# A change to a kernel

A Trainium2 kernel in raw Bass. Each change is traced through the code before it is run; then its result is given, and at the end why.

## The inputs

From the reference program:

~~~python
kernel_name = 'mk_xattn_seq_d1_seqx_r2_4a6faf'
~~~

The reference program's inputs, by name, type and shape:

~~~text
x: float32 [2, 2048, 512]
ctx_1024: float32 [2, 77, 512]
L0_xattn_enc_in_w: float32 [1536, 512]
L0_xattn_enc_in_b: float32 [1536]
L0_xattn_enc_out_w: float32 [512, 512]
L0_xattn_enc_out_b: float32 [512]
L0_xattn_enc_ff1_w: float32 [2048, 512]
L0_xattn_enc_ff1_b: float32 [2048]
L0_xattn_enc_ff2_w: float32 [512, 2048]
L0_xattn_enc_ff2_b: float32 [512]
L0_xattn_enc_n1_s: float32 [512]
L0_xattn_enc_n1_b: float32 [512]
L0_xattn_enc_n2_s: float32 [512]
L0_xattn_enc_n2_b: float32 [512]
L0_xattn_enc_rel: float32 [256, 16]
L0_xattn_dec_sa_in_w: float32 [1536, 512]
L0_xattn_dec_sa_in_b: float32 [1536]
L0_xattn_dec_sa_out_w: float32 [512, 512]
L0_xattn_dec_sa_out_b: float32 [512]
L0_xattn_dec_ca_in_w: float32 [1536, 512]
L0_xattn_dec_ca_in_b: float32 [1536]
L0_xattn_dec_ca_out_w: float32 [512, 512]
L0_xattn_dec_ca_out_b: float32 [512]
L0_xattn_dec_ff1_w: float32 [2048, 512]
L0_xattn_dec_ff1_b: float32 [2048]
L0_xattn_dec_ff2_w: float32 [512, 2048]
L0_xattn_dec_ff2_b: float32 [512]
L0_xattn_dec_n1_s: float32 [512]
L0_xattn_dec_n1_b: float32 [512]
L0_xattn_dec_n2_s: float32 [512]
L0_xattn_dec_n2_b: float32 [512]
L0_xattn_dec_n3_s: float32 [512]
L0_xattn_dec_n3_b: float32 [512]
L0_xattn_dec_rel_self: float32 [256, 16]
L0_xattn_dec_rel_cross: float32 [256, 16]
~~~

## The kernel

This version passes the check below. Parts that the changes do not touch are left out, as marked.

~~~python
from contextlib import ExitStack
import concourse.bass as bass
from concourse import mybir
F32 = mybir.dt.float32
F32R = mybir.dt.float32r
ALU = mybir.AluOpType
ACT = mybir.ActivationFunctionType
AX_X = mybir.AxisListType.X
P = 128
B, T, S, D, H, DFF = 2, 2048, 77, 512, 16, 2048
HD = D // H
KC = D // P
FC = DFF // P
TOK = B * T
GW = 512
NG = TOK // GW
# ... lines 17 to 89 left out
class SplitWeights:
# ... lines 91 to 104 left out
    def run(self, pool):
        for n in range(len(self.jobs)):
            self.load(pool, n)
            if n:
                self.split(pool, n - 1)
        self.split(pool, len(self.jobs) - 1)
class Norm:
    def __init__(self, k, name, sb_cols, ident):
# ... lines 113 to 122 left out
        self.s = k.sems(name, "stat counted aggr eps std rstd normed turned scaled hi low")
# ... lines 124 to 128 left out
    def normalise(self, dve, g, x, counted=False):
        s = self.s
        if not counted:
            for i in range(TT):
                self.stats(dve, x, i)
        dve.wait_ge(s["stat"], TT * g + TT)
        dve.sem_inc(s["counted"], 1)
        for i in range(TT):
            dve.bn_aggr(self.mv[:, i, :], self.stat6[:, i, :]).then_inc(s["aggr"], 1)
        dve.wait_ge(s["aggr"], TT * g + TT)
        dve.tensor_scalar(self.std[:], self.mv[:, :, 1], EPS, None, ALU.add).then_inc(s["eps"], 1)
        dve.wait_ge(s["std"], g.n + 1)
        dve.reciprocal(self.rstd[:], self.std[:]).then_inc(s["rstd"], 1)
        dve.wait_ge(s["rstd"], g.n + 1)
        waits(dve, s["turned"], KC * g)
        for i in range(TT):
            dve.tensor_scalar(self.xn[:, i, :], x[:, i, :], self.mv[:, i, 0:1], self.rstd[:, i:i + 1],
                              ALU.subtract, ALU.mult).then_inc(s["normed"], 1)
    def root(self, act, g):
        act.wait_ge(self.s["eps"], g.n + 1)
        act.activation(self.std[:], self.std[:], ACT.Sqrt).then_inc(self.s["std"], 1)
# ... lines 150 to 177 left out
    def pair(self, par, c, cols=slice(None)):
        return self.hi[:, par, c, cols], self.lo[:, par, c, cols]
class Step:
    def __init__(self, t, i, unroll=2, nbuf=2):
        self.t, self.i, self.unroll, self.nbuf = t, i, unroll, nbuf
    def __add__(self, k):
        return Step(self.t, self.i + k, self.unroll, self.nbuf)
    @property
    def n(self):
        return self.t * self.unroll + self.i
    def __rmul__(self, k):
        return self.t * (self.unroll * k) + self.i * k
    @property
    def par(self):
        return self.i % self.nbuf
    @property
    def uses(self):
        return self.t * (self.unroll // self.nbuf) + self.i // self.nbuf
    def cols(self, width):
        start = self.t * (self.unroll * width) + self.i * width
        return slice(start, start + width) if isinstance(start, int) else bass.ds(start, width)
def run(engine, count, slot, unroll=2, nbuf=2, tail=1):
    blocks = count // unroll
    for i in range(unroll):
        slot(Step(0, i, unroll, nbuf), tail * unroll)
    with engine.Fori(1, blocks - tail) as t:
        for i in range(unroll):
            slot(Step(t, i, unroll, nbuf), tail * unroll)
    for t in range(blocks - tail, blocks):
        for i in range(unroll):
            slot(Step(t, i, unroll, nbuf), count - 1 - t * unroll - i)
# ... lines 209 to 235 left out
def project(k, io, dr, ident, w, split):
# ... lines 237 to 239 left out
    with k:
# ... lines 241 to 248 left out
        norm = Norm(k, "ln1", lncols, ident)
# ... lines 250 to 302 left out
        def group(g):
            return Step(0, g, NG)
        block = k.block()
        @block.sync
        def _(sp):
# ... lines 308 to 352 left out
            for i in range(NG):
                g = group(i)
                if i + 2 < NG:
# ... lines 356 to 375 left out
            for n in range(4):
                sp.wait_ge(s[f"q{n}"], 16 * 2 * NG)
            for n in range(2):
                sp.wait_ge(s[f"v{n}"], 16 * NG // 2)
# ... lines 380 to 382 left out
        def _(pool):
# ... lines 384 to 387 left out
            split.run(pool)
        @block.tensor
        def _(pe):
# ... lines 391 to 463 left out
            for i in range(NG):
                g = group(i)
                norm.wait_ready(pe, g)
                for m in range(NM):
                    p = NM * i + m
                    if m in (4, 5) and i + 1 < NG:
# ... lines 470 to 483 left out
        def _(act):
# ... lines 485 to 497 left out
            norm.root(act, group(0))
            norm.scale(act, group(0), 0, (s["mm"], 0))
            for i in range(NG):
                g = group(i)
                if i + 1 < NG:
                    norm.root(act, group(i + 1))
                for m in range(NM):
                    p = NM * i + m
                    if m == 4 and i + 1 < NG:
# ... lines 507 to 515 left out
        def _(dve):
# ... lines 517 to 597 left out
            norm.normalise(dve, group(0), x[:, 0], counted=True)
# ... lines 599 to 613 left out
            for i in range(NG):
                g = group(i)
                if i + 1 < NG:
                    dve.wait_ge(s[f"x{1 - g.par}"], 16 * (i // 2) + 16)
                    norm.normalise(dve, group(i + 1), x[:, 1 - g.par])
                for m in range(NM):
                    p = NM * i + m
                    if m == 4 and i + 1 < NG:
# ... lines 622 to 694 left out
def self_attention(k, name, dr, ident, weights, early):
# ... lines 696 to 730 left out
    with k:
# ... lines 732 to 749 left out
        def _(sp):
# ... lines 751 to 782 left out
            def slot(n, left):
# ... lines 784 to 795 left out
            run(sp, N, slot, UNROLL)
# ... lines 797 to 801 left out
        def _(pool):
            pool.wait_ge(s["in0"], 16 * 13)
            weights.run(pool)
# ... lines 805 to 817 left out
        def _(pe):
# ... lines 819 to 860 left out
            def slot(n, left):
# ... lines 862 to 870 left out
            run(pe, N, slot, UNROLL)
        @block.scalar
        def _(act):
# ... lines 874 to 889 left out
            def slot(n, left):
# ... lines 891 to 895 left out
            run(act, N, slot, UNROLL)
        @block.vector
        def _(dve):
# ... lines 899 to 943 left out
            def slot(n, left):
# ... lines 945 to 951 left out
            run(dve, N, slot, UNROLL)
def cross_values(t):
    return t[0:S, 0:B * H * VW].rearrange("p (b h e) -> p b h e", b=B, h=H)
def cross_attention(k, io, dr, ident, w, split, src, dst, early):
    nc = k.nc
    wo_h, wo_l = w
    NQ, NE = NG * KC, NG * TT
# ... lines 959 to 961 left out
    with k:
# ... lines 963 to 979 left out
        s = k.sems("ca", "zero1 key1 near brow q0 q1 q2 score biased shift exp sum inverse normal"
                         " turned copied value high low product added done y0 y1 y2 y3 st0 st1 st2 st3")
# ... lines 982 to 994 left out
        def _(sp):
# ... lines 996 to 1001 left out
            def load_y(e):
                waits(sp, s[f"st{e % YB}"], 16 * (e // YB))
                sp.dma_start(y[:, e % YB], src[:, e, :]).then_inc(s[f"y{e % YB}"], 16)
# ... lines 1005 to 1018 left out
            for e in range(YB):
                load_y(e)
            load_k(1)
            for q in slots():
# ... lines 1023 to 1025 left out
                if has(e, NE):
                    sp.wait_ge(s["done"], e + 1)
                    sp.dma_start(dst[:, e, :], y[:, e % YB]).then_inc(s[f"st{e % YB}"], 16)
                    if has(e + YB, NE):
                        load_y(e + YB)
# ... lines 1031 to 1060 left out
        def _(pe):
# ... lines 1062 to 1090 left out
            def project(e, cs):
                g, i = e // TT, e % TT
                if cs[0] == 0:
                    if e == 0:
                        pe.wait_ge(split.s["lo"], KC)
                    pe.wait_ge(s["low"], KC * (g + 1))
                    waits(pe, s["done"], e - 1)
                t = slice(i * P, (i + 1) * P)
                for c in cs:
                    for x, (a, ww) in enumerate(((oh, wo_h), (oh, wo_l), (ol, wo_h))):
                        last = pe.matmul(ops[e % 2][:], a[:, g % 2, c, t], ww[:, c, :],
                                         start=(c == 0 and x == 0), stop=(c == KC - 1 and x == 2))
                if cs[-1] == KC - 1:
                    last.then_inc(s["product"], 1)
            for q in slots():
                e = q - LAG
                for half in range(2):
# ... lines 1108 to 1113 left out
                    if has(e, NE):
                        project(e, (2 * half, 2 * half + 1))
# ... lines 1116 to 1118 left out
        def _(act):
# ... lines 1120 to 1132 left out
            def high(q):
                g, m, _ = chunk(q)
                act.wait_ge(s["value"], q + 1)
                waits(act, s["product"], TT * (g - 1))
                act.activation(oh[:, g % 2, m, :], ov[:], ACT.Copy).then_inc(s["high"], 1)
            for q in slots():
                if has(q - 2):
                    high(q - 2)
# ... lines 1141 to 1148 left out
        def _(dve):
# ... lines 1150 to 1168 left out
            def low(q):
                g, m, _ = chunk(q)
                dve.wait_ge(s["high"], q + 1)
                dve.tensor_tensor(ol[:, g % 2, m, :], ov[:], raw(oh[:, g % 2, m, :]), ALU.subtract).then_inc(s["low"], 1)
            def residual(e):
                dve.wait_ge(s["product"], e + 1)
                dve.wait_ge(s["added"], e + 1)
                dve.tensor_tensor(y[:, e % YB], ops[e % 2][:], y[:, e % YB], ALU.add).then_inc(s["done"], 1)
            for q in slots():
                if has(q - 2):
                    low(q - 2)
                for half in range(2):
                    n = TT * (q + LEAD) + 2 * half
                    if has(n, TT * NQ):
                        shift(n)
                        shift(n + 1)
                    if has(n - 2, TT * NQ):
                        sums(n - 2)
                        sums(n - 1)
                        inverse(n - 2)
                    if half == 0 and has(q - LAG - 1, NE):
                        residual(q - LAG - 1)
            residual(NE - 1)
def attention_out(k, name, io, dr, ident, w, src, dst, wq):
    nc = k.nc
    wo_h, wo_l = w
    with k:
        ot = k.sb(f"{name}o_ot", [P, 2, KC, GW])
        rb = k.sb(f"{name}o_rb", [P, 2, KC, GW])
        oh = k.sb(f"{name}o_oh", [P, 2, KC, GW], F32R)
        ol = k.sb(f"{name}o_ol", [P, 2, KC, GW], F32R)
        y = k.sb(f"{name}o_y", [P, 2, TT, D])
        sums = k.sb(f"{name}o_sums", [P, B * T * H // P])
        inv = k.sb(f"{name}o_inv", [P, B * T * H // P])
        brow = k.sb(f"{name}o_brow", [P, D])
        ops = [k.ps(f"{name}_ops{i}", [P, GW]) for i in range(4)]
        s = k.sems(f"{name}_out", "cols sums inv invst o0 o1 y0 y1 mul hi lo mm biased y st0 st1")
        if wq:
            lncols = k.sb(f"{name}o_lncols", [P, 2, KC])
            bcol = k.sb(f"{name}o_bcol", [P, KC])
            qst = k.sb(f"{name}o_qst", [P, KC, 2, GW], F32R)
            qps = [k.ps(f"{name}_qps{i}", [P, GW]) for i in range(2)]
            norm = Norm(k, f"{name}_ln", lncols, ident)
            sq = k.sems(f"{name}q", "mm hi ev held q0 q1 q2 q3")
        block = k.block()
        ncol = 48 if wq else 16
        @block.sync
        def _(sp):
            E = T * B // P * H
            sp.dma_start(sums[:],
                         dr["o"][:, HD, :].rearrange("h (e t) -> h e t", t=E)).then_inc(s["sums"], 16)
            def load_o(g):
                waits(sp, s["lo"], KC * g - KC)
                for j in range(HC):
                    sp.dma_start(ot[j * HD:(j + 1) * HD, g.par],
                                 dr["o"].rearrange("(c j) d t -> j d c t", j=HC)[j, 0:HD, :, g.cols(GW)]).then_inc(s[f"o{g.par}"], 16)
            def load_inv(g):
                for j in range(HC):
                    sp.dma_start(rb[j * HD:(j + 1) * HD, g.par],
                                 dr["inv"].ap().rearrange("(c j) t -> j c t", j=HC)[j, :, g.cols(GW)].partition_broadcast(HD))\
                      .then_inc(s[f"o{g.par}"], 16)
            def load_y(g):
                waits(sp, s[f"st{g.par}"], 16 * g.uses)
                if wq:
                    waits(sp, norm.s["normed"], TT * g - TT)
                sp.dma_start(y[:, g.par], src[:, g.cols(TT), :]).then_inc(s[f"y{g.par}"], 16)
            load_o(Step(0, 0))
            sp.dma_start(brow[:], io[f"{name}_bo"].partition_broadcast(P)).then_inc(s["cols"], 16)
            if wq:
                sp.dma_start(lncols[:], io["ln2"]).then_inc(s["cols"], 16)
                sp.dma_start(bcol[:], io["ca_bq"]).then_inc(s["cols"], 16)
            sp.wait_ge(s["inv"], 1)
            sp.dma_start(dr["inv"].ap().rearrange("h (e t) -> (h e) t", t=E), inv[:]).then_inc(s["invst"], 16)
            sp.wait_ge(s["invst"], 16)
            load_inv(Step(0, 0))
            load_y(Step(0, 0))
            load_o(Step(0, 1))
            load_inv(Step(0, 1))
            load_y(Step(0, 1))
            def store_y(g):
                sp.wait_ge(s["y"], TT * g + TT)
                sp.dma_start(dst[:, g.cols(TT), :], y[:, g.par]).then_inc(s[f"st{g.par}"], 16)
# ... lines 1251 to 1264 stand in the diff
                        sp.sem_inc(sq["held"], 1)
                        sp.dma_start(dr["qk"][0][:, m * P:(m + 1) * P, g.cols(GW)].rearrange("l p t -> p l t"),
                                     raw(qst[:, m])).then_inc(sq[f"q{m}"], 16)
            run(sp, NG, slot, tail=2)
            for i in range(2):
                sp.wait_ge(s[f"st{i}"], 16 * NG // 2)
            for m in range(KC if wq else 0):
                sp.wait_ge(sq[f"q{m}"], 16 * NG)
        @block.gpsimd
        def _(pool):
            pool.wait_ge(s["cols"], ncol)
            def slot(g, left):
                pool.wait_ge(s[f"y{g.par}"], 16 * g.uses + 16)
                for i in range(TT):
                    pool.tensor_tensor(y[:, g.par, i, :], y[:, g.par, i, :], brow[:], ALU.add).then_inc(s["biased"], 1)
            run(pool, NG, slot)
        @block.tensor
        def _(pe):
            if wq:
                norm.start(pe)
                pe.sem_inc(sq["ev"], 1)
            def project(g):
                waits(pe, s["y"], TT * g)
                for i in range(TT):
                    t = slice(i * P, (i + 1) * P)
                    if i == 0:
                        pe.wait_ge(s["lo"], KC * g + KC)
# ... lines 1292 to 1302 stand in the diff
                        waits(pe, sq["ev"], KC * g + m)
                        cols = slice(m * P, (m + 1) * P)
                        product(pe, qps[m % 2][:], [((wq[0][:, c, cols], wq[1][:, c, cols]), norm.pair(g.par, c))
                                                    for c in range(KC)]).then_inc(sq["mm"], 1)
                    if left:
                        norm.transpose(pe, g + 1)
            run(pe, NG, slot)
        @block.scalar
        def _(act):
            def high(g):
                for c in range(KC):
                    act.wait_ge(s["mul"], KC * g + c + 1)
                    if c == 0:
                        waits(act, s["mm"], TT * g - TT)
# ... lines 1317 to 1331 stand in the diff
                        waits(act, sq[f"q{m}"], 16 * g)
                        act.activation(qst[:, m, 0, :], qps[m % 2][:], ACT.Identity,
# ... lines 1334 to 1340 stand in the diff
            dve.reciprocal(inv[:], sums[:]).then_inc(s["inv"], 1)
            def multiply(g, c):
                if c == 0:
                    dve.wait_ge(s[f"o{g.par}"], 128 * g.uses + 128)
                dve.tensor_tensor(ot[:, g.par, c, :], ot[:, g.par, c, :], rb[:, g.par, c, :], ALU.mult)\
                   .then_inc(s["mul"], 1)
            def low(g, c):
                dve.wait_ge(s["hi"], KC * g + c + 1)
                dve.tensor_tensor(ol[:, g.par, c, :], ot[:, g.par, c, :], raw(oh[:, g.par, c, :]), ALU.subtract)\
                   .then_inc(s["lo"], 1)
            def residual(g, further):
                for i in range(TT):
                    if further:
                        multiply(g + 1, i)
                    dve.wait_ge(s["mm"], TT * g + i + 1)
                    dve.wait_ge(s["biased"], TT * g + i + 1)
                    dve.tensor_tensor(y[:, g.par, i, :], ops[i][:], y[:, g.par, i, :], ALU.add).then_inc(s["y"], 1)
                    if further and i:
                        low(g + 1, i - 1)
# ... lines 1360 to 1367 stand in the diff
                multiply(Step(0, 0), c)
            for c in range(KC):
                low(Step(0, 0), c)
# ... lines 1371 to 1380 stand in the diff
                        dve.scalar_tensor_tensor(qst[:, m, 1, :], qps[m % 2][:], bcol[:, m:m + 1],
# ... lines 1382 to 1388 stand in the diff
        lncols = k.sb("ff_lncols", [P, 2, KC])
        b1 = k.sb("ff_b1", [P, FC])
        b2 = k.sb("ff_b2", [P, D])
        y = k.sb("ff_y", [P, 2, TT, D])
        free = room[0][:].rearrange("p l c t -> p (l c t)")
        hf = room[1][:, 0:2 * GW].rearrange("p (f t) -> p f t", f=2)
        hh, hl = (free[:, 2 * GW * i:2 * GW * (i + 1)].rearrange("p (f t) -> p f t", f=2) for i in range(2))
        fps = [k.ps(f"ff_f{i}", [P, GW]) for i in range(2)]
        ops = [k.ps(f"ff_o{i}", [P, D]) for i in range(4)]
        norm = Norm(k, "ff_ln", lncols, ident)
        s = k.sems("ff", "cols y0 y1 mm relu hi lo used biased y st0 st1")
        block = k.block()
        @block.sync
        def _(sp):
            def load_y(g):
                waits(sp, s[f"st{g.par}"], 16 * g.uses)
                sp.dma_start(y[:, g.par], src[:, g.cols(TT), :]).then_inc(s[f"y{g.par}"], 16)
            load_y(Step(0, 0))
            sp.dma_start(lncols[:], io["ln3"]).then_inc(s["cols"], 16)
            sp.dma_start(b1[:], io["ff_b1"]).then_inc(s["cols"], 16)
            sp.dma_start(b2[:], io["ff_b2"].partition_broadcast(P)).then_inc(s["cols"], 16)
            def slot(g, left):
                if left:
                    load_y(g + 1)
                sp.wait_ge(s["y"], TT * g + TT)
                sp.dma_start(io["out"][:, g.cols(TT), :], y[:, g.par]).then_inc(s[f"st{g.par}"], 16)
            run(sp, NG, slot)
            for i in range(2):
                sp.wait_ge(s[f"st{i}"], 16 * NG // 2)
        @block.gpsimd
        def _(pool):
            W2.run(pool)
            pool.wait_ge(s["cols"], 48)
            def slot(g, left):
                pool.wait_ge(norm.s["normed"], TT * g + TT)
                for i in range(TT):
                    pool.tensor_tensor(y[:, g.par, i, :], y[:, g.par, i, :], b2[:], ALU.add).then_inc(s["biased"], 1)
            run(pool, NG, slot)
        @block.tensor
        def _(pe):
            norm.start(pe)
            for name in ("relu", "lo", "used"):
                pe.sem_inc(s[name], 1)
            def first(g, f):
                if f == 0:
                    norm.wait_ready(pe, g)
                waits(pe, s["relu"], FC * g + f)
                cols = slice(f * P, (f + 1) * P)
                product(pe, fps[f % 2][:], [((w1[0][:, c, cols], w1[1][:, c, cols]), norm.pair(g.par, c))
                                            for c in range(KC)]).then_inc(s["mm"], 1)
            def second(g, f):
                if f == 0:
                    waits(pe, s["y"], TT * g)
                pe.wait_ge(s["lo"], FC * g + f + 2)
                for i in range(TT):
                    t = slice(i * P, (i + 1) * P)
                    for n, (a, b) in enumerate(((hh, w2[0]), (hh, w2[1]), (hl, w2[0]))):
                        last = pe.matmul(ops[i][:], a[:, f % 2, t], b[:, f, :],
                                         start=(f == 0 and n == 0), stop=(f == FC - 1 and n == 2))
                last.then_inc(s["used"], 1)
            norm.transpose(pe, Step(0, 0))
            first(Step(0, 0), 0)
            def slot(g, left):
                for f in range(FC):
                    if f + 1 < FC:
                        first(g, f + 1)
                    elif left:
                        first(g + 1, 0)
                    if f == 9 and left:
                        norm.transpose(pe, g + 1)
                    if isinstance(g.n, int) and g.n == 0:
                        pe.wait_ge(W2.s["lo"], 2 * f + 2)
                    second(g, f)
            run(pe, NG, slot)
        @block.scalar
        def _(act):
            act.wait_ge(s["cols"], 48)
            norm.root(act, Step(0, 0))
            norm.scale(act, Step(0, 0), 0, (s["mm"], 0))
            def slot(g, left):
                for f in range(FC):
                    if f == 5 and left:
                        norm.root(act, g + 1)
# ... lines 1472 to 1479 left out
            run(act, NG, slot)
        @block.vector
        def _(dve):
            dve.wait_ge(s["cols"], 48)
            dve.wait_ge(s["y0"], 16)
            norm.normalise(dve, Step(0, 0), y[:, 0])
            norm.low(dve, Step(0, 0), 0)
            def slot(g, left):
                for f in range(FC):
                    if f == 5 and left:
                        dve.wait_ge(s[f"y{1 - g.par}"], 16 * (g + 1).uses + 16)
                        norm.normalise(dve, g + 1, y[:, 1 - g.par])
# ... lines 1492 to 1500 left out
            run(dve, NG, slot)
def transformer(nc, io):
# ... lines 1503 to 1505 left out
    y1, y2 = scratch("y1", (P, NG * TT, D)), scratch("y2", (P, NG * TT, D))
# ... lines 1507 to 1515 left out
    with k:
        ident = k.sb("ident", [P, P])
        with k:
# ... lines 1519 to 1522 left out
            project(k, io, dr, ident, wqkv, split)
        with k:
            early = [k.sb("ca_k0", [P, 2, KC, HC * S], F32R), k.sb("ca_v", [P, B * H * VW])]
            with k:
                wo = [k.sb(f"sa_wo{i}", [P, KC, D], F32R) for i in range(2)]
                wq = [k.sb(f"ca_wq{i}", [P, KC, D], F32R) for i in range(2)]
                split = SplitWeights(k, "out_w", [(io[n][:, c], w[0][:, c, :], w[1][:, c, :])
                                                  for n, w in (("sa_wo", wo), ("ca_wq", wq)) for c in range(KC)], D)
                self_attention(k, "sa", dr, ident, split, early)
                attention_out(k, "sa", io, dr, ident, wo, io["x"], y1.ap(), wq)
# ... lines 1533 to 1548 left out
def kernel(**inputs):
# ... lines 1550 to 1599 left out
    io = {n: nc.dram_tensor(f"in_{n}", v.shape, mybir.dt.from_np(v.dtype), kind="ExternalInput").ap()
          for n, v in arrays.items()}
    io["out"] = nc.dram_tensor("out_y", (P, NG * TT, D), F32, kind="ExternalOutput").ap()
# ... lines 1603 to 1605 left out
~~~

## The check

Each version is built for the chip and then run in the instruction-level simulator with its race detector on. The run must end, and the outputs must be finite and agree with the reference within bounds. A version can fail by a data race, a semaphore race, a deadlock, NaN or inf, wrong values, a read of memory that it has not written, or a refusal by the build. The simulator fills memory that was never written with NaN and refuses most reads of bytes that still belong to an earlier tile.

## Change 1, to the kernel above

~~~diff
--- before.py
+++ after.py
@@ -1251,14 +1251,17 @@
             load_o(Step(0, 2))
             load_inv(Step(0, 2))
             store_y(Step(0, 0))
+            load_o(Step(0, 3))
+            load_inv(Step(0, 3))
+            load_y(Step(0, 2))
             def slot(g, left):
-                if left >= 3:
-                    load_o(g + 3)
-                    load_inv(g + 3)
+                if left >= 4:
+                    load_o(g + 4)
+                    load_inv(g + 4)
                 if left >= 1:
                     store_y(g + 1)
-                if left >= 2:
-                    load_y(g + 2)
+                if left >= 3:
+                    load_y(g + 3)
                 if wq:
                     for m in range(KC):
                         sp.wait_ge(sq["ev"], KC * g + m + 2)
@@ -1292,11 +1295,12 @@
                     product(pe, ops[i][:], [((oh[:, g.par, c, t], ol[:, g.par, c, t]), (wo_h[:, c, :], wo_l[:, c, :]))
                                             for c in range(KC)]).then_inc(s["mm"], 1)
             project(Step(0, 0))
+            project(Step(0, 1))
             if wq:
                 norm.transpose(pe, Step(0, 0))
             def slot(g, left):
-                if left:
-                    project(g + 1)
+                if left >= 2:
+                    project(g + 2)
                 if wq:
                     norm.wait_ready(pe, g)
                     for m in range(KC):
@@ -1317,15 +1321,17 @@
                     act.activation(oh[:, g.par, c, :], ot[:, g.par, c, :], ACT.Copy).then_inc(s["hi"], 1)
             high(Step(0, 0))
             high(Step(0, 1))
+            if wq:
+                norm.root(act, Step(0, 0))
+            high(Step(0, 2))
             act.wait_ge(s["cols"], ncol)
             if wq:
-                norm.root(act, Step(0, 0))
                 norm.scale(act, Step(0, 0), 0, (sq["mm"], 0))
             def slot(g, left):
-                if left >= 2:
-                    high(g + 2)
                 if wq and left:
                     norm.root(act, g + 1)
+                if left >= 3:
+                    high(g + 3)
                 if wq:
                     for m in range(KC):
                         act.wait_ge(sq["mm"], KC * g + m + 1)
@@ -1334,7 +1340,7 @@
                                        bias=bcol[:, m:m + 1]).then_inc(sq["hi"], 1)
                 if wq and left:
                     norm.scale(act, g + 1, 1 - g.par, (sq["mm"], KC * g))
-            run(act, NG, slot)
+            run(act, NG, slot, tail=2)
         @block.vector
         def _(dve):
             dve.wait_ge(s["sums"], 16)
@@ -1360,8 +1366,6 @@
                     if wq:
                         dve.wait_ge(s["y"], TT * g + i + 1)
                         norm.stats(dve, y[:, g.par], i)
-                if wq:
-                    norm.normalise(dve, g, y[:, g.par], counted=True)
                 if further:
                     low(g + 1, KC - 1)
             for c in range(KC):
@@ -1371,10 +1375,15 @@
             residual(Step(0, 0), True)
             dve.wait_ge(s["cols"], ncol)
             if wq:
+                norm.normalise(dve, Step(0, 0), y[:, 0], counted=True)
+            residual(Step(0, 1), True)
+            if wq:
                 norm.low(dve, Step(0, 0), 0)
             def slot(g, left):
-                if left:
-                    residual(g + 1, left >= 2)
+                if wq and left:
+                    norm.normalise(dve, g + 1, y[:, 1 - g.par], counted=True)
+                if left >= 2:
+                    residual(g + 2, left >= 3)
                 if wq:
                     for m in range(KC):
                         dve.wait_ge(sq["hi"], KC * g + m + 1)
@@ -1382,7 +1391,7 @@
                                                  raw(qst[:, m, 0, :]), ALU.add, ALU.subtract).then_inc(sq["ev"], 1)
                 if wq and left:
                     norm.low(dve, g + 1, 1 - g.par)
-            run(dve, NG, slot)
+            run(dve, NG, slot, tail=2)
 def feed_forward(k, io, dr, ident, w1, w2, W2, src, room):
     nc = k.nc
     with k:
~~~

### Trace

1. The hunks, in order; all in `attention_out`, called with `wq` set.
   - SP prologue and slot: `load_o`/`load_inv` for group 3 and `load_y` for group 2 move up; the slot loads o four ahead and y three ahead. Touches `ot`, `rb`, `y`, semaphores `o0/o1`, `y0/y1`.
   - PE: `project(1)` moves to the prologue; the slot projects g+2 under `left >= 2`. Touches `oh`, `ol`, the four `ops` banks, `mm`.
   - ACT: root(0) goes before `high(2)`; the slot does root(g+1), then `high(g + 3)`; `tail=2`.
   - DVE: `normalise` leaves `residual`; the prologue does normalise(0), then residual(1); the slot does normalise(g+1), then residual(g+2); `tail=2`.

2. Trip counts. NG = 4096/512 = 8, unroll 2, blocks = 4.
   - With tail=2 the calls are g=0,1 (left 4), `Fori(1, 2)` for g=2,3 (left 4), then g=4..7 with left 3,2,1,0.
   - SP: `left >= 4` gives load_o(4..7); `left >= 3` gives load_y(3..7); store_y(1..7). Each group occurs once, counting the prologue.
   - ACT: `left >= 3` gives high(3..7). DVE: `left >= 2` gives residual(2..7), with `further` true through g=4, so multiply(7) is issued in residual(6) and residual(7) has False. normalise(1..7).
   - PE keeps tail=1: left is 2 through g=5 (`Fori(1, 3)`), then 1, 0. `left >= 2` gives project(2..7). All counts close.

3. Does load_o overwrite `ot`/`rb` too early? `waits(sp, s["lo"], KC * g - KC)`: load_o(3) waits lo >= 8, which is low of groups 0 and 1, the last readers of ot[1]. Slot g=2 issues load_o(6) and waits lo >= 20, groups 0..4. high(4) read ot[0] before low(4) through `hi`, and multiply(4) read rb[0] before that through `mul`. load_inv follows the same wait on SP. The wait value travels with the argument, so the earlier call takes the right one.

4. Can `o0/o1` be met by the wrong DMAs? Eight DMAs of 16 make 128 per group. multiply(3) waits o1 >= 128*1+128 = 256. load_o(5) increments o1 only after lo >= 16, which needs low(3), which needs multiply(3) past its wait. At most one group is in flight per semaphore at each wait, as the Trainium skill asks of DMA semaphores: one per slot in flight, and only the full count means landed.

5. y buffers. load_y(2) waits st0 >= 16 (store of group 0 landed) and normed >= 4 (normalise(0) has read y[0]). In slot 0, load_y(3) waits st1 >= 16 and normed >= 8, so normalise(1) has read y[1]. Pool adds `brow` after `y0`/`y1` reaches 16*uses+16; residual(2) waits biased >= 9..12 before writing y[0]. Is normalise(1) in slot 0 reading y[1] still holding group 1? The only writer of y[1] after residual(1) is load_y(3) and what follows it, held by normed >= 8. The delay of normalise costs no data.

6. Do the statistics of two groups mix in `stat6`? DVE order is stats(0), normalise(0), stats(1), then normalise(1) at the head of slot 0, then stats(2). normalise(1) waits stat >= 8 when exactly 8 have been issued. stats(1) rewrites `stat6` after normalise(0) passed `dve.wait_ge(s["aggr"], TT * g + TT)`, so the aggregation has finished reading. In slot g=3: normalise(4) waits stat >= 20, and stats(5) follows. The single `mv` is rewritten by bn_aggr(1) after norm.low(0) sits between, fed by turned(0), hence by normed(0); the body of norm.low is left out. Independently, `wait_ge(s["y"], ...)` on later ops stands between them too. `xn`: normalise(1) waits turned >= 4, transposes of group 0 done.

7. PSUM `ops`: project(g+2) begins with `waits(pe, s["y"], TT * g)`. project(1) waits y >= 4, so all four banks have been read by residual(0). In slot 3, project(5) waits y >= 20. Matmul and DVE read never overlap on a bank: residual waits mm >= TT*g+i+1 for bank i, and PE has by then moved on from bank i, to which the next project returns only behind its wait on `y`.

8. `oh`/`ol`: high(3) waits mm >= 8, so project(1) has finished with oh[1]; then low(3) waits hi, so ol[1] inherits that. high(2) waits mm >= 4. project(2) waits lo >= 12, which means oh[0] and ol[0] both hold group 2.

9. Prologue liveness.
   - DVE: multiply(0), low(0), residual(0) with multiply(1)/low(1); ACT high(0), high(1) serve it; PE project(0) gives mm 1..4. No new wait.
   - normalise(0) raises eps; ACT is at root(0), which was placed before high(2). Had it followed high(2), multiply(2) in residual(1) would lie behind normalise(0); the placement avoids that cycle.
   - residual(1): multiply(2) needs o0 >= 256, from load_o(2) (lo >= 4); mm 5..8 need project(1), which waits lo >= 8 and y >= 4, both raised in residual(0). low(2) needs high(2), now at the head of ACT.
   - PE then transposes group 0 (normed 4 raised); ACT scale(0); DVE norm.low(0).

10. Steady liveness, slot g.
   - DVE normalise(g+1): std from ACT root(g+1), the first item of ACT's slot; turned >= KC*(g+1) from PE's transpose(g) at the end of slot g-1, which follows q products of g-1, whose `ev` DVE raised in slot g-1.
   - residual(g+2): load_o(g+3) and load_y(g+2) sit in SP slot g-1, which need lo of g+1 and normed of g, both from DVE by slot g-1. mm(g+2) comes from the head of PE slot g, needing lo(g+2) and y(g+1) from DVE slot g-1. hi(g+3) comes from ACT after root(g+1).
   - ACT then evacuates q(g), waiting sq q{m} >= 16*g, from SP slot g-1 stores, which need ev of g-1. SP is held first by load_y(g+2) on normed of g, raised at the head of DVE slot g-1. No edge points forward.
   - PE transpose(g+1) needs normed(g+1), raised before residual(g+2). norm.low(g+1) then follows scale(g+1). Closed.

11. End of run: slot 5: normalise(6), residual(7, False), without low(8). Slot 6: normalise(7). Slot 7 only evacuates q. PE slot 6 transposes group 7; SP slot 6 stores y(7). The final waits st 64 and q 128 match eight groups.

12. Semaphore scale, operands and space are unchanged: no new buffer, dtype or bank. The body of `stats`, `transpose` and `scale` is left out; the calls reach them in the same relative order per engine as the argument g requires.

13. Weighing: no fault followed from the printed lines. The riskiest new access is residual(g+2) writing y[g.par] and re-using `stat6` one group after normalise; it is closed by `waits(sp, norm.s["normed"], TT * g - TT)` and the `aggr` wait. The remaining doubt is a hidden wait in Norm on `counted`. The forecast is that the version passes.

Verdict before the run: it passes the check (chance of passing: 88 in 100).

### Result

The version passed the check.

## Why change 1 passed

A near version deadlocked:

~~~text
DeadlockException: Deadlock detected!
simulate(): machine quiescent with 51 timeline(s) still parked — deadlock:
  core 0 I-19644: parked on SemWait { wait: SyncWait { sync_type: semaphore, id: 224, ant_name: Some("sa_ln_normed"), wait_mode: sem_ge_imm, wait_value: Some(4), wait_reg: None }, receive_overhead_ns: 0 }
  core 0 I-19842: parked on SemWait { wait: SyncWait { sync_type: semaphore, id: 208, ant_name: Some("sa_out_y0"), wait_mode: sem_ge_reg, wait_value: None, wait_reg: Some("Pool_tmp_19839") }, receive_overhead_ns: 35 }
[cut]
~~~

From that version to this one:

~~~diff
--- before.py
+++ after.py
@@ -1322,8 +1322,9 @@
             high(Step(0, 0))
             high(Step(0, 1))
+            if wq:
+                norm.root(act, Step(0, 0))
             high(Step(0, 2))
             act.wait_ge(s["cols"], ncol)
             if wq:
-                norm.root(act, Step(0, 0))
                 norm.scale(act, Step(0, 0), 0, (sq["mm"], 0))
             def slot(g, left):
~~~

The easiest place to break is the ACT prologue. `high(Step(0, 2))` waits `mul` >= 9, and that count comes from `multiply` of group 2 inside `residual(Step(0, 1), True)`. On DVE that call now stands after `norm.normalise(dve, Step(0, 0), ...)`, which stops at `dve.wait_ge(s["std"], g.n + 1)` until ACT runs `root` of group 0. With `norm.root(act, Step(0, 0))` ahead of `high(Step(0, 2))`, ACT needs only `eps`, which DVE has already raised.

The near version had `root` behind `high(2)`: ACT waited on `mul`, DVE on `std`, and neither could move. The message fits. `sa_ln_normed` never reached 4, the wait that `load_y(Step(0, 2))` makes (I-19644 is likely that one; PE's transpose could also wait there). Without that load, Pool stays at `sa_out_y0`, likely for group 2. The printed part names neither the ACT nor the DVE wait, so that pair comes from the code.

The slot keeps the same order: `root(act, g + 1)` before `high(g + 3)`, whose products come from `residual(g + 2, ...)` after `normalise(g + 1)`.

The order of the calls comes from the code. The rule behind it is on the Trainium skill's page "PSUM — Partial Sum Buffer": the ScalarE and VectorE queues are strict FIFO, so a wait there holds everything behind it.

The trace in hindsight. The forecast was right. Step 9 decided it: it names the cycle that `high(2)` before `root(0)` would make, and the near run then showed that order deadlocking. Step 10 carries the order through the steady slots. Recounted and agreeing: left 4, 4, 4, 4, 3, 2, 1, 0; `lo` >= 8 and >= 20; `o1` >= 256; `stat` >= 8 and >= 20; `mm` >= 8; final waits of 64 and 128.

Step 6 on `mv` leaned partly on the left-out body of `norm.low`, and step 12 on the left-out bodies of `stats`, `transpose` and `scale`. The pass settles both for the simulator only; no run on a chip is shown.

To carry over. When software pipelining moves one engine's producer behind a handshake with a second engine, check that the second engine answers the handshake before it waits for that producer, in the prologue and in the slot alike.
